# A change to a kernel

A Trainium2 kernel in Tile for eight cores. Each change is traced through the code before it is run; then its result is given, and at the end why.

## The inputs

From the reference program:

~~~python
kernel_name = 'mk_adaln_d1_jaxref_r4_b24731'
~~~

The reference program's inputs, by name, type and shape, before any split over the cores:

~~~text
L0_attn_x: bfloat16 [1, 4096, 256]
L0_attn_Wq: bfloat16 [256, 256]
L0_attn_Wk: bfloat16 [256, 256]
L0_attn_Wv: bfloat16 [256, 256]
L0_attn_Wg: bfloat16 [256, 256]
L0_attn_Wgk1: bfloat16 [256, 16]
L0_attn_Wgk2: bfloat16 [16, 256]
L0_attn_bgk2: bfloat16 [256]
L0_attn_gamma: bfloat16 [256]
L0_attn_beta: bfloat16 [256]
L0_attn_Wout: bfloat16 [256, 256]
L0_ffn_W1: bfloat16 [8, 256, 1024]
L0_ffn_b1: bfloat16 [8, 1024]
L0_ffn_W2: bfloat16 [8, 1024, 256]
L0_ffn_b2: bfloat16 [8, 256]
L0_ffn_Wr: bfloat16 [256, 8]
L0_ffn_br: bfloat16 [8]
L0_c: bfloat16 [1, 256]
L0_wmod: bfloat16 [256, 1536]
~~~

## The kernel

This version passes the check below. Parts that the changes do not touch are left out, as marked.

~~~python
import numpy as np
import ml_dtypes
from contextlib import ExitStack
import concourse.bass as bass
import concourse.tile as tile
from concourse import mybir
F32 = mybir.dt.float32
BF = mybir.dt.bfloat16
ACT = mybir.ActivationFunctionType
ALU = mybir.AluOpType
NPBF = ml_dtypes.bfloat16
GROUPS = [list(range(8))]
NOSYNC = mybir.DependencyInfo(mybir.DependencyClass.NoSync, mybir.DependencyReason.DATA)
SYNC = mybir.DependencyInfo(mybir.DependencyClass.Sync, mybir.DependencyReason.DATA)
CAP = 192
WIN = 128
def input_shard_spec():
    return {"L0_attn_x": (None, ("core_a", "core_b", "hbm"), None)}
def _consts():
    i = np.arange(128)
    ident = np.eye(128)
    causal = (i[:, None] <= i[None, :]).astype(np.float32)
    tri_mid = (causal - 0.5) * (-1.0 / 16)
    strict = (i[:, None] < i[None, :]).astype(np.float32)
    same = (i[:, None] // 16 == i[None, :] // 16).astype(np.float32)
# ... lines 26 to 37 left out
    iota = np.broadcast_to(np.arange(1, CAP + 1)[None, :], (128, CAP))
    up = (np.arange(4)[:, None] // 2 + np.arange(8)[None, :]) % 2 == 0
# ... lines 40 to 44 left out
def _rank_table():
    t = np.zeros((8, 2), np.float32)
    t[1:, 0] = 1.0
    return t
def kernel(tc: tile.TileContext, ins: dict, outs: list) -> None:
# ... lines 50 to 52 left out
    T = x_d.shape[1]
    NT = T // 128
    V, S, G, P, Y = nc.vector, nc.scalar, nc.gpsimd, nc.tensor, nc.sync
    ca_np, cb_np = _consts()
    NA, NB = ca_np.shape[1], cb_np.shape[1]
# ... lines 58 to 61 left out
    pid_v = nc.vector.partition_id()
    state = {"pre": None, "since": []}
    def preload(name):
        p = S.preload_act_table_set(name)
        for i in state["since"]:
            tc.add_manual_dep(p.ins, i.ins.name, NOSYNC, reason="table order")
        if state["pre"] is not None:
            tc.add_manual_dep(p.ins, state["pre"].ins.name, NOSYNC, reason="table order")
        state["pre"], state["since"] = p, []
    def act(*a, **k):
        i = S.activation(*a, **k)
        tc.add_manual_dep(i.ins, state["pre"].ins.name, NOSYNC, reason="table order")
        state["since"].append(i)
        return i
    with ExitStack() as es:
        sb = es.enter_context(tc.sbuf_pool(name="sb", bufs=1))
        wk = es.enter_context(tc.sbuf_pool(name="wk", bufs=2))
        ps = es.enter_context(tc.psum_pool(name="ps", bufs=1))
        def pt(shape, dt, name, tag, bufs):
            return ps.tile(shape, dt, name=name, tag=tag, bufs=bufs)
        tr = lambda shape, dt, name: pt(shape, dt, name, "tr", 2)
        mm = lambda shape, dt, name: pt(shape, dt, name, "mm", 2)
        sct = lambda shape, dt, name: pt(shape, dt, name, "sc", 2)
        acct = lambda shape, dt, name: pt(shape, dt, name, "acc", 2)
        preload("natural_log_exp_and_others")
        kview = lambda n: ins[n][:].rearrange("(k p) n -> p k n", p=128)
        x_sb = sb.tile([128, NT, 256], BF, name="x_sb")
        xv = x_d[0].rearrange("(j p) d -> p j d", p=128)
        Y.dma_start(out=x_sb[:, 0:2, :], in_=xv[:, 0:2, :])
        csta = sb.tile([128, NA], BF, name="csta")
        c_sb = sb.tile([128, 2], BF, name="c_sb")
        S.dma_start(out=c_sb[:], in_=ins["L0_c"][0].rearrange("(k p) -> p k", p=128))
        S.dma_start(out=csta[:], in_=csta_d[:, :])
        Y.dma_start(out=x_sb[:, 2:4, :], in_=xv[:, 2:4, :])
        wmod = sb.tile([128, 2, 1536], BF, name="wmod")
        wm_v = ins["L0_wmod"][:].rearrange("(k p) n -> p k n", p=128)
        Y.dma_start(out=wmod[:, :, 0:512], in_=wm_v[:, :, 0:512])
        wgk1 = sb.tile([128, 2, 16], BF, name="wgk1")
        S.dma_start(out=wgk1[:], in_=kview("L0_attn_Wgk1"))
        wgk2 = sb.tile([17, 256], BF, name="wgk2")
        G.dma_start(out=wgk2[0:16, :], in_=ins["L0_attn_Wgk2"][:, :])
        G.dma_start(out=wgk2[16:17, :], in_=ins["L0_attn_bgk2"][:].unsqueeze(0))
        wq = sb.tile([128, 2, 256], BF, name="wq")
        wkv = sb.tile([128, 2, 512], BF, name="wkv")
        wg = sb.tile([128, 2, 256], BF, name="wg")
        wo = sb.tile([128, 2, 256], BF, name="wo")
# ... lines 108 to 110 left out
        rank_sb = sb.tile([128, 2], F32, name="rank_sb")
        Y.dma_start(out=rank_sb[:], in_=rank_d[bass.ds(pid_y, 1), :].broadcast_to([128, 2]))
        cstb = sb.tile([128, NB], BF, name="cstb")
# ... lines 114 to 117 left out
        rows = sb.tile([68, 128], BF, name="rows")
# ... lines 119 to 121 left out
        wr = sb.tile([128, 2, 8], BF, name="wr")
        Y.dma_start(out=wr[:], in_=kview("L0_ffn_Wr"))
        br = sb.tile([1, 8], BF, name="br")
        Y.dma_start(out=br[:], in_=ins["L0_ffn_br"][:].unsqueeze(0))
        b2 = sb.tile([8, 256], BF, name="b2")
        Y.dma_start(out=b2[:], in_=ins["L0_ffn_b2"][:, :])
        w1 = [sb.tile([128, 2, 1024], BF, name=f"w1_{e}") for e in range(8)]
        w2 = [sb.tile([128, 8, 256], BF, name=f"w2_{e}") for e in range(8)]
        def load_expert(e):
            a = Y.dma_start(out=w1[e][:], in_=ins["L0_ffn_W1"][e].rearrange("(k p) n -> p k n", p=128))
            b = Y.dma_start(out=w2[e][:], in_=ins["L0_ffn_W2"][e].rearrange("(b p) n -> p b n", p=128))
            return a, b
        EARLY = 2
# ... lines 135 to 137 left out
        def cut(t, n):
            nonlocal o0
            o0 += n
            return t[:, o0 - n : o0]
        ident = cut(csta, 128)
        tri_mid = cut(csta, 128)
        same = cut(csta, 128)
# ... lines 145 to 151 left out
        onesm = cut(cstb, 128)
        iota = cut(cstb, CAP)
        sgn = cut(cstb, 32)
        off = cut(cstb, 32)
        ENG = mybir.EngineType
        es.enter_context(manual := ExitStack())
        manual.enter_context(tc.manual_schedule(engines={ENG.PE, ENG.DVE, ENG.Activation, ENG.Pool}))
        warm = sb.tile([128, 512], BF, name="warm")
        V.memset(warm[:], 0.0)
        eps = sb.tile([128, 1], F32, name="eps")
        V.memset(eps[:], 1e-5)
        ones = sb.tile([1, 128], BF, name="ones")
        V.memset(ones[:], 1.0)
        z1T = sb.tile([17, T], BF, name="z1T")
        G.memset(z1T[:], 1.0)
        R = sb.tile([128, 2, 13, 16], BF, name="R")
        G.memset(R[:], 0.0)
        st_in = sb.tile([128, 264], F32, name="st_in")
        G.memset(st_in[:], 0.0)
        lt = sb.tile([128, NT, 32], F32, name="lt")
        G.memset(lt[:], 0.0)
        onesf = sb.tile([128, 128], F32, name="onesf")
        G.memset(onesf[:], 1.0)
        Pms = [sb.tile([128, NT, 2, CAP], BF, name=f"Pm{i}") for i in range(2)]
        Pws = [sb.tile([128, NT, 2, CAP], BF, name=f"Pw{i}") for i in range(2)]
        for t in Pms + Pws:
            G.memset(t[:], 0.0)
        wps = acct([128, 512], F32, "wps")
        def spin(n, w=512):
            for i in range(n):
                P.matmul(wps[:, 0:w], warm[:, 0:128], warm[:, 0:w], start=True, stop=True)
        spin(9)
        def stats(xin, mv):
            st = wk.tile([128, 6], F32, name="st", bufs=4)
            V.bn_stats(st[:], xin)
            V.bn_aggr(mv, st[:])
        def rstd(var, rs):
            act(rs, var, ACT.Ln, bias=eps[:])
            act(rs, rs, ACT.Exp, scale=-0.5)
        mv1 = sb.tile([128, NT, 2], F32, name="mv1")
        rs1 = sb.tile([128, NT], F32, name="rs1")
        sc = sb.tile([128, 2], F32, name="sc")
        act(sc[:], c_sb[:], ACT.Exp, scale=-1.0)
        st1 = sb.tile([128, NT, 6], F32, name="st1")
# ... lines 196 to 203 left out
        scb = sb.tile([128, 2], BF, name="scb")
# ... lines 205 to 207 left out
        xn = sb.tile([128, NT, 256], BF, name="xn")
        def ln_apply(j):
            V.tensor_scalar(xn[:, j, :], x_sb[:, j, :], mv1[:, j, 0:1], rs1[:, j : j + 1], ALU.subtract, ALU.mult)
        def mod_mm(offs):
            mp = tr([128, 2 * len(offs)], F32, "mp")
            for vi, o_ in enumerate(offs):
                for b in range(2):
                    for k in range(2):
                        P.matmul(mp[:, vi * 2 + b : vi * 2 + b + 1], wmod[:, k, o_ + b * 128 : o_ + b * 128 + 128],
                                 scb[:, k : k + 1], start=(k == 0), stop=(k == 1))
            return mp
        def tpose(g):
            tp = tr([128, 2, 2, 128], BF, "tp")
            for i in range(2):
                for k in range(2):
                    P.transpose(tp[:, k, i, :], xn[:, 2 * g + i, k * 128 : k * 128 + 128], ident)
            return tp
        mp = mod_mm((0, 256))
        hT = sb.tile([128, 2, T], BF, name="hT")
        m1 = sb.tile([128, 4], F32, name="m1")
        def h_evac(g, k, tp):
            ts = slice(g * 256, g * 256 + 256)
            if k == 0:
                V.tensor_scalar(hT[:, 0, ts], tp[:, 0].rearrange("p i t -> p (i t)"), m1[:, 2:3], m1[:, 0:1], ALU.mult, ALU.add)
            else:
                S.activation(hT[:, 1, ts], tp[:, 1].rearrange("p i t -> p (i t)"), ACT.Identity, scale=m1[:, 3:4], bias=m1[:, 1:2])
        z1p = mm([16, T], F32, "z1p")
        def z1(g):
            ts = slice(g * 256, g * 256 + 256)
            for k in (0, 1):
                P.matmul(z1p[:, ts], wgk1[:, k, :], hT[:, k, ts], start=(k == 0), stop=(k == 1))
            V.tensor_copy(z1T[0:16, ts], z1p[:, ts])
        def z2(g):
            zp = sct([128, 2, 256], F32, "zp")
            for i in range(2):
                P.matmul(zp[:, i, :], z1T[:, (g * 2 + i) * 128 : (g * 2 + i + 1) * 128], wgk2[:], start=True, stop=True)
            return zp
        def kv_proj(g, w0, tag):
            kp = tag([128, 2, 256], F32, "kp")
            for i in range(2):
                j = g * 2 + i
                for k in range(2):
                    P.matmul(kp[:, i, :], hT[:, k, j * 128 : j * 128 + 128], wkv[:, k, w0 : w0 + 256], start=(k == 0), stop=(k == 1))
            return kp
        tps = []
        for j in range(NT):
            ln_apply(j)
            if j % 2 == 1:
                tps.append(tpose(j // 2))
        V.tensor_copy(m1[:, 0:2], mp[:, 0:2])
        V.tensor_scalar(m1[:, 2:4], mp[:, 2:4], 1.0, None, ALU.add)
        for g in range(2):
            h_evac(g, 0, tps[g])
            h_evac(g, 1, tps[g])
        sp = sb.tile([128, NT, 256], BF, name="sp")
        z1(0)
        z1(1)
        spin(1, 256)
        zp0 = z2(0)
        act(sp[:, 0:2, :], zp0[:], ACT.Softplus, scale=-1.0)
        zp1 = z2(1)
        act(sp[:, 2:4, :], zp1[:], ACT.Softplus, scale=-1.0)
        preload("natural_log_exp_and_others")
        kp0 = kv_proj(0, 0, mm)
        k_sb = sb.tile([128, NT, 256], BF, name="k_sb")
        par = sb.tile([128, 2], F32, name="par")
        V.tensor_copy(par[:], par_b)
        blkf = sb.tile([128, 8], F32, name="blkf")
        V.tensor_copy(blkf[:], blk)
        vmf = sb.tile([128, 16], F32, name="vmf")
        V.tensor_copy(vmf[:], vmask)
        V.tensor_copy(k_sb[:, 0:2, :], kp0[:])
        Ep = sb.tile([128, NT, 256], F32, name="Ep")
        vb = sb.tile([128, NT, 256], BF, name="vb")
        def cum(g):
            gp = sct([128, 2, 256], F32, "gp")
            for i in range(2):
                P.matmul(gp[:, i, :], tri_mid, sp[:, g * 2 + i, :], start=True, stop=True)
            return gp
        gp0 = cum(0)
        kp1 = kv_proj(1, 0, mm)
        V.tensor_copy(k_sb[:, 2:4, :], kp1[:])
        gp1 = cum(1)
        tcol = tr([128, 2, 12], F32, "tcol")
        for b in range(2):
            for j in range(NT):
                P.matmul(tcol[:, b, :], sp[:, j, b * 128 : b * 128 + 128], coef[:, j * 12 : j * 12 + 12],
                         start=(j == 0), stop=(j == NT - 1))
        vp0 = kv_proj(0, 256, acct)
        vp1 = kv_proj(1, 256, acct)
        ecol = sb.tile([128, 2, 12], F32, name="ecol")
        act(ecol[:], tcol[:], ACT.Exp)
        Em0 = wk.tile([128, 2, 256], F32, name="Em")
        act(Em0[:], gp0[:], ACT.Exp, scale=-1.0)
        Em1 = wk.tile([128, 2, 256], F32, name="Em")
        act(Em1[:], gp1[:], ACT.Exp, scale=-1.0)
        G.tensor_tensor(R[:, :, 1:13, :], ecol[:].unsqueeze(3).broadcast_to([128, 2, 12, 16]),
                        vmf[:].unsqueeze(1).unsqueeze(1).broadcast_to([128, 2, 12, 16]), ALU.mult)
        V.scalar_tensor_tensor(vb[:, 0:2, :], Em0[:], 1e30, vp0[:], ALU.min, ALU.mult)
        V.scalar_tensor_tensor(vb[:, 2:4, :], Em1[:], 1e30, vp1[:], ALU.min, ALU.mult)
        kT = sb.tile([128, 2, T], BF, name="kT")
        qT = sb.tile([128, 2, T], BF, name="qT")
        qE = sb.tile([128, 2, NT, 2, 128], BF, name="qE")
        def kq_proj(w_ap, dst):
            kp2 = mm([128, T], F32, "kp2")
            for k in range(2):
                P.matmul(kp2[:], w_ap(k), hT[:, k, :], start=(k == 0), stop=(k == 1))
            S.copy(dst, kp2[:])
        kq_proj(lambda k: wkv[:, k, 0:128], kT[:, 0, :])
        Dc = mm([128, 2, 13, 16], F32, "Dc")
        kvp = tr([128, NT, 2, 2, 16], F32, "kvp")
        for j in range(NT):
            if j == 2:
                P.matmul(Dc[:].rearrange("p b c v -> p (b c v)"), same, R[:].rearrange("p b c v -> p (b c v)"), start=True, stop=True)
            for b in range(2):
                for qd in range(4):
                    c0 = b * 128 + qd * 32
                    P.matmul(kvp[qd * 32 : qd * 32 + 32, j, b].rearrange("p a v -> p (a v)"), k_sb[:, j, c0 : c0 + 32],
                             vb[:, j, c0 : c0 + 32], start=True, stop=True)
        Ds = sb.tile([128, 2, 13, 16], F32, name="Ds")
        S.copy(Ds[:], Dc[:])
        act(Ep[:, 0:2, :], gp0[:], ACT.Exp)
        act(Ep[:, 2:4, :], gp1[:], ACT.Exp)
        kq_proj(lambda k: wkv[:, k, 128:256], kT[:, 1, :])
        kq_proj(lambda k: wq[:, k, 0:128], qT[:, 0, :])
        kq_proj(lambda k: wq[:, k, 128:256], qT[:, 1, :])
        pay = sb.tile([128, 64], F32, name="pay")
        kve = sb.tile([128, NT, 2, 16], F32, name="kve")
        V.tensor_scalar(kve[:], kvp[:, :, :, 0, :], par[:, 0:1], None, ALU.mult)
        d0 = sb.tile([128, 2, 16, NT], F32, name="d0")
        V.tensor_copy(d0[:], Ds[:, :, 0:4, :].rearrange("p b c v -> p b v c"))
        kvx = sb.tile([128, NT, 2, 16], F32, name="kvx")
        V.scalar_tensor_tensor(kvx[:], kvp[:, :, :, 1, :], par[:, 1:2], kve[:], ALU.mult, ALU.add)
        V.tensor_scalar(pay[:, 32:64].rearrange("p (b v) -> p b v", b=2), Ds[:, :, 12, :], rank_sb[:, 0:1], None, ALU.mult)
        d1 = sb.tile([128, 2, 16, NT], F32, name="d1")
        V.tensor_tensor(d1[:], kvx[:].rearrange("p j b v -> p b v j"), Ds[:, :, 8:12, :].rearrange("p b c v -> p b v c"), ALU.mult)
        pre = sb.tile([128, 2, 16, NT], F32, name="pre")
# ... lines 345 to 347 left out
        every = sb.tile([128, 8, 64], F32, name="every")
        with tc.collective(replica_groups=GROUPS, shared_outs=[every[:]], sems=1) as cc:
            (recv,) = cc.sems
            inc = cc.remote_dma_broadcast_einops(every[:], pay[:], remote_sem=recv, repeat="R p f -> S p R f")
            cc.wait_inc(recv, inc, acquire=[every[:]])
        lt_i = V.tensor_tensor(lt[:, 1:NT, :].rearrange("p c (b v) -> p b v c", b=2), pre[:, :, :, 0 : NT - 1],
                               Ds[:, :, 9:12, :].rearrange("p b c v -> p b v c"), ALU.mult)
        for e in range(EARLY, 8):
            for d in load_expert(e):
                tc.add_manual_dep(d.ins, lt_i.ins.name, SYNC, reason="weights after the state exchange")
        for b in range(2):
            qv = qT[:, b, :].rearrange("p (j t) -> p j t", t=128)
            for a in range(2):
                V.tensor_scalar(qE[:, b, :, a, :], qv, par[:, a : a + 1], None, ALU.mult)
        A = sb.tile([128, NT, 4, 4, 128], BF, name="A", tag="big")
        ops = [acct([128, 2, 256], F32, f"op{g}") for g in range(NT // 2)]
        def score(j, qd):
            r0 = qd * 32
            sps = sct([128, 2, 2, 128], F32, "sps")
            for b in range(2):
                P.matmul(sps[:, b].rearrange("p a t -> p (a t)"), kT[r0 : r0 + 32, b, j * 128 : j * 128 + 128],
                         qE[r0 : r0 + 32, b, j, :, :].rearrange("p a t -> p (a t)"), start=True, stop=True)
            sv = sps[:].rearrange("p b a t -> p (b a) t")
            if qd % 2 == 1:
                raw = wk.tile([128, 4, 128], BF, name="raw", bufs=3)
                S.copy(raw[:], sv)
                G.affine_select(A[:, j, qd], raw[:], [[0, 4], [1, 128]], ALU.is_ge, 0.0, base=0, channel_multiplier=-1)
            else:
                V.tensor_tensor(A[:, j, qd], sv, causal.unsqueeze(1).broadcast_to([128, 4, 128]), ALU.mult)
        def av(j):
            for qd in range(4):
                for b in range(2):
                    for a in range(2):
                        h = b * 8 + qd * 2 + a
                        P.matmul(ops[j // 2][:, j % 2, h * 16 : h * 16 + 16], A[:, j, qd, b * 2 + a, :], vb[:, j, h * 16 : h * 16 + 16],
                                 start=(j % 2 == 0 and qd == 0 and b == 0 and a == 0), stop=False, skip_group_check=True)
        mp = mod_mm((768, 1024, 512, 1280))
        m2 = sb.tile([128, 8], F32, name="m2")
        V.tensor_copy(m2[:], mp[:])
        V.tensor_scalar(m2[:, 2:4], m2[:, 2:4], 1.0, None, ALU.add)
        g1 = sb.tile([128, 4], F32, name="g1")
        V.tensor_scalar(g1[:], m2[:, 4:8], 0.0, 2.0, ALU.is_ge, ALU.mult)
        gq = sb.tile([128, 4], F32, name="gq")
        V.scalar_tensor_tensor(gq[:], m2[:, 4:8], -1.0, m2[:, 4:8], ALU.mult, ALU.max)
        ths, gbf = [], []
        gpps = []
        for b in range(2):
            gpp = mm([128, T], F32, "gpp")
            for k in range(2):
                P.matmul(gpp[:], wg[:, k, b * 128 : b * 128 + 128], hT[:, k, :], start=(k == 0), stop=(k == 1))
            gpps.append(gpp)
        score(0, 0)
        score(0, 1)
        for b in range(2):
            th = wk.tile([128, T], F32, name="th")
            act(th[:], gpps[b][:], ACT.Exp, scale=-1.0)
            gc = wk.tile([128, T], BF, name="gc")
            S.copy(gc[:], gpps[b][:])
            ths.append(th)
            gbf.append(gc)
        V.tensor_scalar(gq[:], gq[:], 0.25, None, ALU.max)
        V.scalar_tensor_tensor(g1[:], g1[:], -1.0, gq[:], ALU.add, ALU.mult)
        dgf = sb.tile([128, 4, 128], F32, name="dgf")
        for i in range(4):
            G.tensor_scalar(dgf[:, i, :], ident, g1[:, i : i + 1], None, ALU.mult)
        score(0, 2)
        score(0, 3)
        cols = sb.tile([128, 68], F32, name="cols")
        cp = tr([128, 68], BF, "cp")
        P.transpose(cp[:], rows[:], ident[0:68, 0:68])
        V.tensor_copy(cols[:], cp[:])
        gbp = tr([128, 512], F32, "gbp")
        P.matmul(gbp[:], onesf[:], dgf[:].rearrange("p i f -> p (i f)"), start=True, stop=True)
        evt = sb.tile([128, 64, 8], F32, name="evt")
        V.tensor_copy(evt[:], every[:].rearrange("p r c -> p c r"))
        ef = evt[:].rearrange("p c r -> p (c r)")
        V.tensor_tensor_scan(st_in[:, 1:257], ef[:, 256:512], ef[:, 0:256], 0.0, ALU.mult, ALU.add)
        for b in range(2):
            V.tensor_scalar(ths[b][:], ths[b][:], 1e30, None, ALU.min)
        sS = sb.tile([128, 32], F32, name="sS")
        V.tensor_scalar(sS[:].unsqueeze(2), st_in[:, 0:256].rearrange("p (v r) -> p v r", r=8)[:, :, bass.ds(pid_v, 1)],
                        rank_sb[:, 0:1], None, ALU.mult)
        score(1, 0)
        score(1, 1)
        gab = sb.tile([128, 2, 256], F32, name="gab")
        S.copy(gab[:].rearrange("p i f -> p (i f)"), gbp[:])
        gb_b = gab[:, 1, :]
        for b in range(2):
            act(ths[b][:], ths[b][:], ACT.Ln, bias=1.0)
        sd = sb.tile([128, NT, 32], F32, name="sd")
        V.tensor_tensor(sd[:].rearrange("p c (b v) -> p c b v", b=2), Ds[:, :, 4:8, :].rearrange("p b c v -> p c b v"),
                        sS[:].rearrange("p (b v) -> p b v", b=2).unsqueeze(1).broadcast_to([128, NT, 2, 16]), ALU.mult)
        score(1, 2)
        V.tensor_tensor(sd[:], sd[:], lt[:], ALU.add)
        Sm = sb.tile([128, NT, 2, 8, 16], BF, name="Sm")
        blk_b = blkf[:].unsqueeze(1).unsqueeze(3).broadcast_to([128, 2, 8, 16])
        def expand(j, eng):
            eng.tensor_tensor(Sm[:, j], sd[:, j, :].rearrange("p (b v) -> p b v", b=2).unsqueeze(2).broadcast_to([128, 2, 8, 16]),
                              blk_b, ALU.mult)
        av(0)
        score(1, 3)
        wga = sb.tile([128, 2, 256], BF, name="wga")
        for k in range(2):
            G.tensor_tensor(wga[:, k, :], wo[:, k, :], gab[:, 0, :], ALU.mult)
        expand(0, V)
        expand(1, G)
        sg = sb.tile([128, 2, T], BF, name="sg")
        for b in range(2):
            sig = wk.tile([128, T], BF, name="sig")
            act(sig[:], ths[b][:], ACT.Exp, scale=-1.0)
            V.tensor_tensor(sg[:, b, :], sig[:], gbf[b][:], ALU.mult)
        wos = sb.tile([128, 2, 256], BF, name="wos")
        wob = sb.tile([128, 2, 256], BF, name="wob")
        for k in range(2):
            S.activation(wos[:, k, :], wga[:, k, :], ACT.Copy, scale=cols[:, 64 + k : 65 + k])
            S.activation(wob[:, k, :], wga[:, k, :], ACT.Copy, scale=cols[:, 66 + k : 67 + k])
        score(2, 0)
        score(2, 1)
        av(1)
        x2 = sb.tile([128, NT, 256], F32, name="x2")
        xn2 = sb.tile([128, NT, 256], BF, name="xn2")
        scs = sb.tile([128, NT, 8], F32, name="scs")
        mx = sb.tile([128, NT, 8], F32, name="mx")
        M = sb.tile([128, NT, 8], BF, name="M")
        Msg = sb.tile([128, NT, 8], BF, name="Msg")
        mv2 = sb.tile([128, NT, 2, 2], F32, name="mv2")
        rs2 = sb.tile([128, NT, 2], F32, name="rs2")
        nm2 = sb.tile([128, NT], F32, name="nm2")
        C = [dict() for _ in range(NT)]
        def s_state(j):
            if j == 1:
                score(2, 2)
                score(2, 3)
                expand(2, V)
                expand(3, G)
            if j == 2:
                av(2)
                for qd in range(4):
                    score(3, qd)
            if j == 3:
                av(3)
            for b in range(2):
                for a in range(2):
                    P.matmul(ops[j // 2][:, j % 2, b * 128 : b * 128 + 128], qE[:, b, j, a, :],
                             Sm[:, j, b].rearrange("p h v -> p (h v)"), start=False, stop=(j % 2 == 1 and b == 1 and a == 1),
                             skip_group_check=True)
        def s_o(j):
            o = wk.tile([128, 256], F32, name="o")
            V.scalar_tensor_tensor(o[:], Ep[:, j, :], 1e30, ops[j // 2][:, j % 2, :], ALU.min, ALU.mult)
            C[j]["o"] = o
            stats(o[:], mv2[:, j, 0, :])
            rstd(mv2[:, j, 0, 1:2], rs2[:, j, 0:1])
        def s_on(j):
            on = wk.tile([128, 256], BF, name="on")
            V.tensor_scalar(on[:], C[j]["o"][:], mv2[:, j, 0, 0:1], rs2[:, j, 0:1], ALU.subtract, ALU.mult)
            op2 = tr([128, 2, 128], BF, "op2")
            for k in range(2):
                P.transpose(op2[:, k, :], on[:, k * 128 : k * 128 + 128], ident)
            C[j]["op2"] = op2
        def s_y(j):
            pr = (mm if j % 2 == 0 else sct)([128, 256], F32, "pr")
            P.matmul(pr[:], ident, x_sb[:, j, :], start=True, stop=False)
            for k in range(2):
                P.matmul(pr[:], sg[:, k, j * 128 : j * 128 + 128], wob[:, k, :], start=False, stop=False)
            yT = wk.tile([128, 2, 128], BF, name="yT")
            V.tensor_tensor(yT[:], C[j]["op2"][:], sg[:, :, j * 128 : j * 128 + 128], ALU.mult)
            for k in range(2):
                P.matmul(pr[:], yT[:, k, :], wos[:, k, :], start=False, stop=(k == 1))
            C[j]["pr"] = pr
        def s_st2(j):
            stats(C[j]["pr"][:], mv2[:, j, 1, :])
            rstd(mv2[:, j, 1, 1:2], rs2[:, j, 1:2])
        def s_xn2(j):
            V.tensor_scalar(nm2[:, j : j + 1], mv2[:, j, 1, 0:1], rs2[:, j, 1:2], -1.0, ALU.mult, ALU.mult)
            S.activation(xn2[:, j, :], C[j]["pr"][:], ACT.Identity, scale=rs2[:, j, 1:2], bias=nm2[:, j : j + 1])
            S.copy(x2[:, j, :], C[j]["pr"][:])
            hp2 = tr([128, 2, 128], BF, "hp2")
            for k in range(2):
                P.transpose(hp2[:, k, :], xn2[:, j, k * 128 : k * 128 + 128], ident)
            C[j]["hp2"] = hp2
        def s_rt(j):
            x2T = wk.tile([128, 2, 128], BF, name="x2T")
            S.copy(x2T[:], C[j]["hp2"][:])
            scp = tr([128, 8], F32, "scp")
            for i in range(2):
                for k in range(2):
                    P.matmul(scp[:], x2T[:, k, :], wr2[:, i, k, :], start=(i == 0 and k == 0), stop=False)
            for i in range(2):
                P.matmul(scp[:], ones[:], brf[:, i, :], start=False, stop=(i == 1))
            C[j]["scp"] = scp
        def s_m(j):
            V.max(mx[:, j, :], C[j]["scp"][:])
            V.tensor_copy(scs[:, j, :], C[j]["scp"][:])
        wrf = sb.tile([128, 2, 8], F32, name="wrf")
        wr2 = sb.tile([128, 2, 2, 8], BF, name="wr2")
# ... lines 543 to 546 left out
        sbc = sb.tile([128, 2, 2], BF, name="sbc")
        G.tensor_copy(sbc[:, 0, :], m2[:, 0:2])
        G.tensor_tensor(sbc[:, 1, :], m2[:, 0:2], sbc[:, 0, :], ALU.subtract)
        b2g = sb.tile([8, 256], BF, name="b2g")
        G.tensor_tensor(b2g[:], b2[:], gab[0:8, 1, :], ALU.mult)
        def router_bias():
            brp = tr([1, 8], F32, "brp")
            for k in range(2):
                for i in range(2):
                    P.matmul(brp[:], sbc[:, i, k : k + 1], wr[:, k, :], start=(k == 0 and i == 0), stop=False)
            P.matmul(brp[:], ones[:, 0:1], br[:], start=False, stop=True)
            V.tensor_copy(brf[:, 0, :], brp[:])
            V.tensor_tensor(brf[:, 1, :], brp[:], brf[:, 0, :], ALU.subtract)
        brf = sb.tile([1, 2, 8], BF, name="brf")
        stages = [s_state, s_o, s_on, s_y, s_st2, s_xn2, s_rt, s_m]
        for step in range(len(stages) + NT - 1):
            if step == 5:
                router_bias()
            for j in range(NT):
                if 0 <= step - j < len(stages):
                    stages[step - j](j)
        preload("gelu_apprx_tanh_and_others")
        V.tensor_tensor(M[:], scs[:], mx[:, :, 1:2].broadcast_to([128, NT, 8]), ALU.is_ge)
        V.tensor_tensor(Msg[:], M[:], sgn.rearrange("p (j e) -> p j e", j=NT), ALU.mult)
        tot = tr([128, 4, 8], F32, "tot")
        P.matmul(tot[:, 0:2, :], strict, M[:, 2:4, :], start=True, stop=False, skip_group_check=True)
        P.matmul(tot[:, 1, :], onesm, M[:, 2, :], start=False, stop=False, skip_group_check=True)
        for j in range(2):
            P.matmul(tot[:, 0:2, :], onesm, M[:, j : j + 1, :].broadcast_to([128, 2, 8]), start=False, stop=False, skip_group_check=True)
        pos = tr([128, NT, 8], F32, "pos")
        pf = pos[:].rearrange("p j e -> p (j e)")
        P.matmul(pf, strict, Msg[:].rearrange("p j e -> p (j e)"), start=True, stop=False, skip_group_check=True)
        P.matmul(pf, ident, off, start=False, stop=False, skip_group_check=True)
        for h in range(2):
            P.matmul(pos[:, 2 * h + 1, :], onesm, Msg[:, 2 * h, :], start=False, stop=(h == 1), skip_group_check=True)
        Mv = sb.tile([128, NT, 8], F32, name="Mv")
        G.tensor_copy(Mv[:, 0:2, :], M[:, 0:2, :])
        V.scalar_tensor_tensor(Mv[:, 2:4, :], tot[:, 0:2, :], float(CAP), M[:, 2:4, :], ALU.is_lt, ALU.mult)
        q1 = sb.tile([128, NT, 8], F32, name="q1")
        V.tensor_tensor(q1[:], pos[:], Mv[:], ALU.mult)
        def win(j, a):
            o_ = 0 if (j // 2 + a) % 2 == 0 else CAP - WIN
            return slice(o_, o_ + WIN)
        def build(pr_, a):
            for j in range(NT):
                e = pr_ * 2 + a
                V.tensor_scalar(Pms[pr_ % 2][:, j, a, win(j, a)], iota[:, win(j, a)], q1[:, j, e : e + 1], None, ALU.is_equal)
        def build_w(pr_, a):
            for j in range(NT):
                e = pr_ * 2 + a
                V.tensor_scalar(Pws[pr_ % 2][:, j, a, win(j, a)], iota[:, win(j, a)], q1[:, j, e : e + 1], wgt[:, j, e : e + 1],
                                ALU.is_equal, ALU.mult)
        hgs, hids, PTs, ys = {}, {}, {}, {}
        def gather(pr_, a):
            hgp = tr([128, 2, CAP], F32, "hgp")
            for k in range(2):
                for j in range(NT):
                    P.matmul(hgp[:, k, win(j, a)], xn2[:, j, k * 128 : k * 128 + 128], Pms[pr_ % 2][:, j, a, win(j, a)],
                             start=(j == 0), stop=(j == NT - 1), skip_group_check=True)
            hg = wk.tile([128, 2, CAP], BF, name="hg", bufs=3)
            V.tensor_scalar(hg[:, 0, :], hgp[:, 0, :], m2[:, 2:3], m2[:, 0:1], ALU.mult, ALU.add)
            if pr_ == 0:
                S.activation(hg[:, 1, :], hgp[:, 1, :], ACT.Identity, scale=m2[:, 3:4], bias=m2[:, 1:2])
            else:
                V.tensor_scalar(hg[:, 1, :], hgp[:, 1, :], m2[:, 3:4], m2[:, 1:2], ALU.mult, ALU.add)
            hgs[pr_ * 2 + a] = hg
        def up(e, b):
            if b == 0:
                hids[e] = wk.tile([128, 8, CAP], BF, name="hid", bufs=4)
            hg, hid = hgs[e], hids[e]
            hp = mm([128, 2, CAP], F32, "hp")
            for i in range(2):
                for k in range(2):
                    P.matmul(hp[:, i, :], w1[e][:, k, (b + i) * 128 : (b + i + 1) * 128], hg[:, k, :], start=(k == 0), stop=(k == 1))
            for i in range(2):
                act(hid[:, b + i, :], hp[:, i, :], ACT.Gelu_apprx_tanh, bias=cols[:, e * 8 + b + i : e * 8 + b + i + 1])
        def rows_of(s):
            return range(2, 4) if s == 1 else range(NT)
        def ptrans(pr_, s):
            Pf = Pws[pr_ % 2][:].rearrange("p j a c -> p j (a c)")
            ptp = tr([128, NT, 128], BF, "ptp")
            for j in rows_of(s):
                P.transpose(ptp[:, j, :], Pf[:, j, s * 128 : s * 128 + 128], ident)
            PT = wk.tile([128, NT, 128], BF, name="PT", bufs=4)
            jl = slice(rows_of(s)[0], NT)
            V.tensor_copy(PT[:, jl, :], ptp[:, jl, :])
            PTs[s] = PT
        def down(pr_, s):
# ... lines 635 to 645 left out
            y = wk.tile([128, 256], BF, name="y", bufs=3)
            V.tensor_tensor(y[:], yp[:], gb_b, ALU.mult)
            ys[s] = y
        def scatter(pr_, s):
            for j in rows_of(s):
                last = pr_ == 3 and ((j < 2 and s == 2) or (j >= 2 and s == 1))
                P.matmul(accs[j // 2][:, j % 2, :], PTs[s][:, j, :], ys[s][:], start=False, stop=last, skip_group_check=True)
        build(0, 0)
        gather(0, 0)
        build(0, 1)
        dlt = sb.tile([128, NT, 1], F32, name="dlt")
        V.tensor_tensor(dlt[:], mx[:, :, 0:1], mx[:, :, 1:2], ALU.subtract)
        act(dlt[:], dlt[:], ACT.Tanh, scale=0.5)
        up(0, 0)
        gather(0, 1)
        wA = sb.tile([128, NT, 2], F32, name="wA")
        V.tensor_scalar(wA[:, :, 0:1], dlt[:], 0.5, 0.5, ALU.mult, ALU.add)
        V.tensor_scalar(wA[:, :, 1:2], dlt[:], -0.5, 0.5, ALU.mult, ALU.add)
        top1 = sb.tile([128, NT, 8], F32, name="top1")
        V.tensor_tensor(top1[:], scs[:], mx[:, :, 0:1].broadcast_to([128, NT, 8]), ALU.is_ge)
        up(0, 2)
        w_t = sb.tile([128, NT, 8], F32, name="w_t")
        V.tensor_tensor(w_t[:], M[:], top1[:], ALU.subtract)
        V.tensor_tensor(w_t[:], w_t[:], wA[:, :, 1:2].broadcast_to([128, NT, 8]), ALU.mult)
        V.tensor_tensor(top1[:], top1[:], wA[:, :, 0:1].broadcast_to([128, NT, 8]), ALU.mult)
        wgt = sb.tile([128, NT, 8], F32, name="wgt")
        V.tensor_tensor(wgt[:], w_t[:], top1[:], ALU.add)
        wbf = sb.tile([128, NT, 8], BF, name="wbf")
        V.tensor_copy(wbf[:], wgt[:])
        build_w(0, 0)
        build(1, 0)
        up(0, 4)
        gather(1, 0)
        up(0, 6)
        build_w(0, 1)
        build(1, 1)
        wTp = sct([8, NT, 128], BF, "wTp")
        for j in range(NT):
            P.transpose(wTp[:, j, :], wbf[:, j, :], ident)
        wT = sb.tile([8, NT, 128], BF, name="wT")
        V.tensor_copy(wT[:], wTp[:])
        accs = [acct([128, 2, 256], F32, f"acc{i}") for i in range(2)]
        fin = sb.tile([128, NT, 256], BF, name="fin")
        up(1, 0)
        for j in range(NT):
            P.matmul(accs[j // 2][:, j % 2, :], wT[:, j, :], b2g[:], start=(j % 2 == 0), stop=False, skip_group_check=True)
        up(1, 2)
        ptrans(0, 0)
        up(1, 4)
        ptrans(0, 2)
        gather(1, 1)
        up(1, 6)
        for pr_ in range(4):
            e1 = pr_ * 2 + 2
            U = (lambda i: up(e1 + i // 4, (i % 4) * 2)) if pr_ < 3 else (lambda i: None)
# ... lines 701 to 733 left out
        allf = sb.tile([128, 8, NT * 256], BF, name="allf", tag="big")
# ... lines 735 to 742 left out
~~~

## The check

Each version is built for the chip and then run in the instruction-level simulator with its race detector on. The run must end, and the outputs must be finite and agree with the reference within bounds. A version can fail by a data race, a semaphore race, a deadlock, NaN or inf, wrong values, a read of memory that it has not written, or a refusal by the build. The simulator fills memory that was never written with NaN and refuses most reads of bytes that still belong to an earlier tile. Tile gives a tile its slot at its first write; tiles of one tag take their slots in the order in which the code first writes them, while other ready work may be reordered; a deadlock over slots is found when the kernel is built. The race detector takes semaphore waits and drains, with what follows from them, as order. Queue order serves between TensorE's matmuls and transposes, except in the row-tile case below; on another engine it does not order a compute instruction's write after an earlier compute instruction's read, whatever the distance. It also counts as data races, when nothing orders them, two engines on one PSUM bank and 32-partition quadrant, reads included; two matmuls from different row tiles of one tiling mode into one bank and quadrant; and two Pool instructions in which different Q7 cores both read or both write the same 16 partitions, the cores being counted from each operand's start partition. A wait on an engine's compute instruction covers its earlier compute instructions. Most reads of SBUF or PSUM bytes last written under another tensor's name are refused, padding included.

## Change 1, to the kernel above

~~~diff
--- before.py
+++ after.py
@@ -180,7 +180,7 @@
         def spin(n, w=512):
             for i in range(n):
                 P.matmul(wps[:, 0:w], warm[:, 0:128], warm[:, 0:w], start=True, stop=True)
-        spin(9)
+        spin(10)
         def stats(xin, mv):
             st = wk.tile([128, 6], F32, name="st", bufs=4)
             V.bn_stats(st[:], xin)
@@ -217,26 +217,24 @@
                                  scb[:, k : k + 1], start=(k == 0), stop=(k == 1))
             return mp
         def tpose(g):
-            tp = tr([128, 2, 2, 128], BF, "tp")
+            tp = [tag([128, 2, 128], BF, "tp") for tag in (tr, sct)]
             for i in range(2):
                 for k in range(2):
-                    P.transpose(tp[:, k, i, :], xn[:, 2 * g + i, k * 128 : k * 128 + 128], ident)
+                    P.transpose(tp[k][:, i, :], xn[:, 2 * g + i, k * 128 : k * 128 + 128], ident)
             return tp
         mp = mod_mm((0, 256))
         hT = sb.tile([128, 2, T], BF, name="hT")
         m1 = sb.tile([128, 4], F32, name="m1")
-        def h_evac(g, k, tp):
+        def h_evac(g, tp):
             ts = slice(g * 256, g * 256 + 256)
-            if k == 0:
-                V.tensor_scalar(hT[:, 0, ts], tp[:, 0].rearrange("p i t -> p (i t)"), m1[:, 2:3], m1[:, 0:1], ALU.mult, ALU.add)
-            else:
-                S.activation(hT[:, 1, ts], tp[:, 1].rearrange("p i t -> p (i t)"), ACT.Identity, scale=m1[:, 3:4], bias=m1[:, 1:2])
-        z1p = mm([16, T], F32, "z1p")
+            V.tensor_scalar(hT[:, 0, ts], tp[0][:].rearrange("p i t -> p (i t)"), m1[:, 2:3], m1[:, 0:1], ALU.mult, ALU.add)
+            S.activation(hT[:, 1, ts], tp[1][:].rearrange("p i t -> p (i t)"), ACT.Identity, scale=m1[:, 3:4], bias=m1[:, 1:2])
         def z1(g):
             ts = slice(g * 256, g * 256 + 256)
+            z1p = mm([16, 256], F32, "z1p")
             for k in (0, 1):
-                P.matmul(z1p[:, ts], wgk1[:, k, :], hT[:, k, ts], start=(k == 0), stop=(k == 1))
-            V.tensor_copy(z1T[0:16, ts], z1p[:, ts])
+                P.matmul(z1p[:], wgk1[:, k, :], hT[:, k, ts], start=(k == 0), stop=(k == 1))
+            V.tensor_copy(z1T[0:16, ts], z1p[:])
         def z2(g):
             zp = sct([128, 2, 256], F32, "zp")
             for i in range(2):
@@ -249,20 +247,22 @@
                 for k in range(2):
                     P.matmul(kp[:, i, :], hT[:, k, j * 128 : j * 128 + 128], wkv[:, k, w0 : w0 + 256], start=(k == 0), stop=(k == 1))
             return kp
+        spin(2)
         tps = []
         for j in range(NT):
             ln_apply(j)
             if j % 2 == 1:
                 tps.append(tpose(j // 2))
-        V.tensor_copy(m1[:, 0:2], mp[:, 0:2])
-        V.tensor_scalar(m1[:, 2:4], mp[:, 2:4], 1.0, None, ALU.add)
+                spin(1, 384)
+            if j == 0:
+                V.tensor_copy(m1[:, 0:2], mp[:, 0:2])
+                V.tensor_scalar(m1[:, 2:4], mp[:, 2:4], 1.0, None, ALU.add)
         for g in range(2):
-            h_evac(g, 0, tps[g])
-            h_evac(g, 1, tps[g])
+            h_evac(g, tps[g])
+            z1(g)
+            spin(1, 256)
+        spin(1, 256)
         sp = sb.tile([128, NT, 256], BF, name="sp")
-        z1(0)
-        z1(1)
-        spin(1, 256)
         zp0 = z2(0)
         act(sp[:, 0:2, :], zp0[:], ACT.Softplus, scale=-1.0)
         zp1 = z2(1)
@@ -284,16 +284,16 @@
             for i in range(2):
                 P.matmul(gp[:, i, :], tri_mid, sp[:, g * 2 + i, :], start=True, stop=True)
             return gp
-        gp0 = cum(0)
         kp1 = kv_proj(1, 0, mm)
         V.tensor_copy(k_sb[:, 2:4, :], kp1[:])
+        gp0 = cum(0)
+        vp0 = kv_proj(0, 256, acct)
         gp1 = cum(1)
         tcol = tr([128, 2, 12], F32, "tcol")
         for b in range(2):
             for j in range(NT):
                 P.matmul(tcol[:, b, :], sp[:, j, b * 128 : b * 128 + 128], coef[:, j * 12 : j * 12 + 12],
                          start=(j == 0), stop=(j == NT - 1))
-        vp0 = kv_proj(0, 256, acct)
         vp1 = kv_proj(1, 256, acct)
         ecol = sb.tile([128, 2, 12], F32, name="ecol")
         act(ecol[:], tcol[:], ACT.Exp)
@@ -314,7 +314,8 @@
                 P.matmul(kp2[:], w_ap(k), hT[:, k, :], start=(k == 0), stop=(k == 1))
             S.copy(dst, kp2[:])
         kq_proj(lambda k: wkv[:, k, 0:128], kT[:, 0, :])
-        Dc = mm([128, 2, 13, 16], F32, "Dc")
+        kq_proj(lambda k: wq[:, k, 0:128], qT[:, 0, :])
+        Dc = tr([128, 2, 13, 16], F32, "Dc")
         kvp = tr([128, NT, 2, 2, 16], F32, "kvp")
         for j in range(NT):
             if j == 2:
@@ -329,8 +330,14 @@
         act(Ep[:, 0:2, :], gp0[:], ACT.Exp)
         act(Ep[:, 2:4, :], gp1[:], ACT.Exp)
         kq_proj(lambda k: wkv[:, k, 128:256], kT[:, 1, :])
-        kq_proj(lambda k: wq[:, k, 0:128], qT[:, 0, :])
         kq_proj(lambda k: wq[:, k, 128:256], qT[:, 1, :])
+        mp2 = mod_mm((768, 1024, 512, 1280))
+        gpps = []
+        for b in range(2):
+            gpp = mm([128, T], F32, "gpp")
+            for k in range(2):
+                P.matmul(gpp[:], wg[:, k, b * 128 : b * 128 + 128], hT[:, k, :], start=(k == 0), stop=(k == 1))
+            gpps.append(gpp)
         pay = sb.tile([128, 64], F32, name="pay")
         kve = sb.tile([128, NT, 2, 16], F32, name="kve")
         V.tensor_scalar(kve[:], kvp[:, :, :, 0, :], par[:, 0:1], None, ALU.mult)
@@ -363,7 +370,7 @@
         ops = [acct([128, 2, 256], F32, f"op{g}") for g in range(NT // 2)]
         def score(j, qd):
             r0 = qd * 32
-            sps = sct([128, 2, 2, 128], F32, "sps")
+            sps = (mm if qd % 2 == 1 else sct)([128, 2, 2, 128], F32, "sps")
             for b in range(2):
                 P.matmul(sps[:, b].rearrange("p a t -> p (a t)"), kT[r0 : r0 + 32, b, j * 128 : j * 128 + 128],
                          qE[r0 : r0 + 32, b, j, :, :].rearrange("p a t -> p (a t)"), start=True, stop=True)
@@ -381,23 +388,7 @@
                         h = b * 8 + qd * 2 + a
                         P.matmul(ops[j // 2][:, j % 2, h * 16 : h * 16 + 16], A[:, j, qd, b * 2 + a, :], vb[:, j, h * 16 : h * 16 + 16],
                                  start=(j % 2 == 0 and qd == 0 and b == 0 and a == 0), stop=False, skip_group_check=True)
-        mp = mod_mm((768, 1024, 512, 1280))
-        m2 = sb.tile([128, 8], F32, name="m2")
-        V.tensor_copy(m2[:], mp[:])
-        V.tensor_scalar(m2[:, 2:4], m2[:, 2:4], 1.0, None, ALU.add)
-        g1 = sb.tile([128, 4], F32, name="g1")
-        V.tensor_scalar(g1[:], m2[:, 4:8], 0.0, 2.0, ALU.is_ge, ALU.mult)
-        gq = sb.tile([128, 4], F32, name="gq")
-        V.scalar_tensor_tensor(gq[:], m2[:, 4:8], -1.0, m2[:, 4:8], ALU.mult, ALU.max)
         ths, gbf = [], []
-        gpps = []
-        for b in range(2):
-            gpp = mm([128, T], F32, "gpp")
-            for k in range(2):
-                P.matmul(gpp[:], wg[:, k, b * 128 : b * 128 + 128], hT[:, k, :], start=(k == 0), stop=(k == 1))
-            gpps.append(gpp)
-        score(0, 0)
-        score(0, 1)
         for b in range(2):
             th = wk.tile([128, T], F32, name="th")
             act(th[:], gpps[b][:], ACT.Exp, scale=-1.0)
@@ -405,65 +396,83 @@
             S.copy(gc[:], gpps[b][:])
             ths.append(th)
             gbf.append(gc)
+        m2 = sb.tile([128, 8], F32, name="m2")
+        V.tensor_copy(m2[:], mp2[:])
+        score(0, 0)
+        score(0, 1)
+        V.tensor_scalar(m2[:, 2:4], m2[:, 2:4], 1.0, None, ALU.add)
+        g1 = sb.tile([128, 4], F32, name="g1")
+        V.tensor_scalar(g1[:], m2[:, 4:8], 0.0, 2.0, ALU.is_ge, ALU.mult)
+        gq = sb.tile([128, 4], F32, name="gq")
+        V.scalar_tensor_tensor(gq[:], m2[:, 4:8], -1.0, m2[:, 4:8], ALU.mult, ALU.max)
         V.tensor_scalar(gq[:], gq[:], 0.25, None, ALU.max)
-        V.scalar_tensor_tensor(g1[:], g1[:], -1.0, gq[:], ALU.add, ALU.mult)
-        dgf = sb.tile([128, 4, 128], F32, name="dgf")
-        for i in range(4):
-            G.tensor_scalar(dgf[:, i, :], ident, g1[:, i : i + 1], None, ALU.mult)
         score(0, 2)
         score(0, 3)
+        V.scalar_tensor_tensor(g1[:], g1[:], -1.0, gq[:], ALU.add, ALU.mult)
+        ghl = sb.tile([128, 2, 4], BF, name="ghl")
+        V.tensor_copy(ghl[:, 0, :], g1[:])
+        V.tensor_tensor(ghl[:, 1, :], g1[:], ghl[:, 0, :], ALU.subtract)
+        dgf = sb.tile([128, 8, 128], BF, name="dgf")
+        V.tensor_tensor(dgf[:], ident.unsqueeze(1).broadcast_to([128, 8, 128]),
+                        ghl[:].rearrange("p h i -> p (h i)").unsqueeze(2).broadcast_to([128, 8, 128]), ALU.mult)
+        score(1, 0)
+        score(1, 1)
+        evt = sb.tile([128, 64, 8], F32, name="evt")
+        V.tensor_copy(evt[:], every[:].rearrange("p r c -> p c r"))
+        ef = evt[:].rearrange("p c r -> p (c r)")
+        for b in range(2):
+            V.tensor_scalar(ths[b][:], ths[b][:], 1e30, None, ALU.min)
+        for b in range(2):
+            act(ths[b][:], ths[b][:], ACT.Ln, bias=1.0)
+        V.tensor_tensor_scan(st_in[:, 1:257], ef[:, 256:512], ef[:, 0:256], 0.0, ALU.mult, ALU.add)
+        score(1, 2)
+        score(1, 3)
+        sS = sb.tile([128, 32], F32, name="sS")
+        V.tensor_scalar(sS[:].unsqueeze(2), st_in[:, 0:256].rearrange("p (v r) -> p v r", r=8)[:, :, bass.ds(pid_v, 1)],
+                        rank_sb[:, 0:1], None, ALU.mult)
+        gbp = tr([128, 512], F32, "gbp")
+        for h in range(2):
+            P.matmul(gbp[:], onesm, dgf[:, h * 4 : h * 4 + 4, :].rearrange("p i f -> p (i f)"), start=(h == 0), stop=(h == 1))
+        gab = sb.tile([128, 2, 256], F32, name="gab")
+        S.copy(gab[:].rearrange("p i f -> p (i f)"), gbp[:])
+        gb_b = gab[:, 1, :]
+        av(0)
         cols = sb.tile([128, 68], F32, name="cols")
         cp = tr([128, 68], BF, "cp")
         P.transpose(cp[:], rows[:], ident[0:68, 0:68])
-        V.tensor_copy(cols[:], cp[:])
-        gbp = tr([128, 512], F32, "gbp")
-        P.matmul(gbp[:], onesf[:], dgf[:].rearrange("p i f -> p (i f)"), start=True, stop=True)
-        evt = sb.tile([128, 64, 8], F32, name="evt")
-        V.tensor_copy(evt[:], every[:].rearrange("p r c -> p c r"))
-        ef = evt[:].rearrange("p c r -> p (c r)")
-        V.tensor_tensor_scan(st_in[:, 1:257], ef[:, 256:512], ef[:, 0:256], 0.0, ALU.mult, ALU.add)
-        for b in range(2):
-            V.tensor_scalar(ths[b][:], ths[b][:], 1e30, None, ALU.min)
-        sS = sb.tile([128, 32], F32, name="sS")
-        V.tensor_scalar(sS[:].unsqueeze(2), st_in[:, 0:256].rearrange("p (v r) -> p v r", r=8)[:, :, bass.ds(pid_v, 1)],
-                        rank_sb[:, 0:1], None, ALU.mult)
-        score(1, 0)
-        score(1, 1)
-        gab = sb.tile([128, 2, 256], F32, name="gab")
-        S.copy(gab[:].rearrange("p i f -> p (i f)"), gbp[:])
-        gb_b = gab[:, 1, :]
-        for b in range(2):
-            act(ths[b][:], ths[b][:], ACT.Ln, bias=1.0)
+        score(2, 0)
+        score(2, 1)
         sd = sb.tile([128, NT, 32], F32, name="sd")
         V.tensor_tensor(sd[:].rearrange("p c (b v) -> p c b v", b=2), Ds[:, :, 4:8, :].rearrange("p b c v -> p c b v"),
                         sS[:].rearrange("p (b v) -> p b v", b=2).unsqueeze(1).broadcast_to([128, NT, 2, 16]), ALU.mult)
-        score(1, 2)
+        V.tensor_copy(cols[:], cp[:])
         V.tensor_tensor(sd[:], sd[:], lt[:], ALU.add)
         Sm = sb.tile([128, NT, 2, 8, 16], BF, name="Sm")
         blk_b = blkf[:].unsqueeze(1).unsqueeze(3).broadcast_to([128, 2, 8, 16])
         def expand(j, eng):
             eng.tensor_tensor(Sm[:, j], sd[:, j, :].rearrange("p (b v) -> p b v", b=2).unsqueeze(2).broadcast_to([128, 2, 8, 16]),
                               blk_b, ALU.mult)
-        av(0)
-        score(1, 3)
         wga = sb.tile([128, 2, 256], BF, name="wga")
         for k in range(2):
             G.tensor_tensor(wga[:, k, :], wo[:, k, :], gab[:, 0, :], ALU.mult)
+        score(2, 2)
+        score(2, 3)
+        av(1)
         expand(0, V)
-        expand(1, G)
+        expand(1, V)
         sg = sb.tile([128, 2, T], BF, name="sg")
+        sigs = []
         for b in range(2):
             sig = wk.tile([128, T], BF, name="sig")
             act(sig[:], ths[b][:], ACT.Exp, scale=-1.0)
-            V.tensor_tensor(sg[:, b, :], sig[:], gbf[b][:], ALU.mult)
+            sigs.append(sig)
+        V.tensor_tensor(sg[:, 0, :], sigs[0][:], gbf[0][:], ALU.mult)
+        V.tensor_tensor(sg[:, 1, :], sigs[1][:], gbf[1][:], ALU.mult)
         wos = sb.tile([128, 2, 256], BF, name="wos")
         wob = sb.tile([128, 2, 256], BF, name="wob")
         for k in range(2):
-            S.activation(wos[:, k, :], wga[:, k, :], ACT.Copy, scale=cols[:, 64 + k : 65 + k])
-            S.activation(wob[:, k, :], wga[:, k, :], ACT.Copy, scale=cols[:, 66 + k : 67 + k])
-        score(2, 0)
-        score(2, 1)
-        av(1)
+            G.tensor_scalar(wos[:, k, :], wga[:, k, :], cols[:, 64 + k : 65 + k], None, ALU.mult)
+            G.tensor_scalar(wob[:, k, :], wga[:, k, :], cols[:, 66 + k : 67 + k], None, ALU.mult)
         x2 = sb.tile([128, NT, 256], F32, name="x2")
         xn2 = sb.tile([128, NT, 256], BF, name="xn2")
         scs = sb.tile([128, NT, 8], F32, name="scs")
@@ -475,17 +484,6 @@
         nm2 = sb.tile([128, NT], F32, name="nm2")
         C = [dict() for _ in range(NT)]
         def s_state(j):
-            if j == 1:
-                score(2, 2)
-                score(2, 3)
-                expand(2, V)
-                expand(3, G)
-            if j == 2:
-                av(2)
-                for qd in range(4):
-                    score(3, qd)
-            if j == 3:
-                av(3)
             for b in range(2):
                 for a in range(2):
                     P.matmul(ops[j // 2][:, j % 2, b * 128 : b * 128 + 128], qE[:, b, j, a, :],
@@ -558,14 +556,48 @@
             V.tensor_copy(brf[:, 0, :], brp[:])
             V.tensor_tensor(brf[:, 1, :], brp[:], brf[:, 0, :], ALU.subtract)
         brf = sb.tile([1, 2, 8], BF, name="brf")
-        stages = [s_state, s_o, s_on, s_y, s_st2, s_xn2, s_rt, s_m]
-        for step in range(len(stages) + NT - 1):
-            if step == 5:
-                router_bias()
-            for j in range(NT):
-                if 0 <= step - j < len(stages):
-                    stages[step - j](j)
+        s_state(0)
+        s_state(1)
+        s_o(0)
+        score(3, 0)
+        score(3, 1)
+        expand(2, V)
+        s_o(1)
+        score(3, 2)
+        score(3, 3)
+        av(2)
+        router_bias()
+        s_on(0)
+        expand(3, V)
+        av(3)
+        s_state(2)
+        s_state(3)
+        s_on(1)
+        s_y(0)
+        s_o(2)
+        s_y(1)
+        s_st2(0)
+        s_o(3)
+        s_st2(1)
+        s_on(2)
+        s_xn2(0)
+        s_y(2)
+        s_xn2(1)
+        s_on(3)
+        s_rt(0)
+        s_st2(2)
+        s_y(3)
+        s_m(0)
+        s_rt(1)
+        s_xn2(2)
+        s_st2(3)
+        s_m(1)
+        s_rt(2)
+        s_xn2(3)
+        s_m(2)
+        s_rt(3)
         preload("gelu_apprx_tanh_and_others")
+        s_m(3)
         V.tensor_tensor(M[:], scs[:], mx[:, :, 1:2].broadcast_to([128, NT, 8]), ALU.is_ge)
         V.tensor_tensor(Msg[:], M[:], sgn.rearrange("p (j e) -> p j e", j=NT), ALU.mult)
         tot = tr([128, 4, 8], F32, "tot")
@@ -587,10 +619,10 @@
         def win(j, a):
             o_ = 0 if (j // 2 + a) % 2 == 0 else CAP - WIN
             return slice(o_, o_ + WIN)
-        def build(pr_, a):
+        def build(pr_, a, eng=V):
             for j in range(NT):
                 e = pr_ * 2 + a
-                V.tensor_scalar(Pms[pr_ % 2][:, j, a, win(j, a)], iota[:, win(j, a)], q1[:, j, e : e + 1], None, ALU.is_equal)
+                eng.tensor_scalar(Pms[pr_ % 2][:, j, a, win(j, a)], iota[:, win(j, a)], q1[:, j, e : e + 1], None, ALU.is_equal)
         def build_w(pr_, a):
             for j in range(NT):
                 e = pr_ * 2 + a
@@ -650,51 +682,51 @@
             for j in rows_of(s):
                 last = pr_ == 3 and ((j < 2 and s == 2) or (j >= 2 and s == 1))
                 P.matmul(accs[j // 2][:, j % 2, :], PTs[s][:, j, :], ys[s][:], start=False, stop=last, skip_group_check=True)
-        build(0, 0)
+        build(0, 0, V)
         gather(0, 0)
-        build(0, 1)
+        build(1, 0, G)
+        build(0, 1, V)
         dlt = sb.tile([128, NT, 1], F32, name="dlt")
         V.tensor_tensor(dlt[:], mx[:, :, 0:1], mx[:, :, 1:2], ALU.subtract)
         act(dlt[:], dlt[:], ACT.Tanh, scale=0.5)
         up(0, 0)
         gather(0, 1)
+        build(1, 1, G)
+        top1 = sb.tile([128, NT, 8], F32, name="top1")
+        V.tensor_tensor(top1[:], scs[:], mx[:, :, 0:1].broadcast_to([128, NT, 8]), ALU.is_ge)
         wA = sb.tile([128, NT, 2], F32, name="wA")
         V.tensor_scalar(wA[:, :, 0:1], dlt[:], 0.5, 0.5, ALU.mult, ALU.add)
         V.tensor_scalar(wA[:, :, 1:2], dlt[:], -0.5, 0.5, ALU.mult, ALU.add)
-        top1 = sb.tile([128, NT, 8], F32, name="top1")
-        V.tensor_tensor(top1[:], scs[:], mx[:, :, 0:1].broadcast_to([128, NT, 8]), ALU.is_ge)
         up(0, 2)
         w_t = sb.tile([128, NT, 8], F32, name="w_t")
         V.tensor_tensor(w_t[:], M[:], top1[:], ALU.subtract)
+        V.tensor_tensor(top1[:], top1[:], wA[:, :, 0:1].broadcast_to([128, NT, 8]), ALU.mult)
         V.tensor_tensor(w_t[:], w_t[:], wA[:, :, 1:2].broadcast_to([128, NT, 8]), ALU.mult)
-        V.tensor_tensor(top1[:], top1[:], wA[:, :, 0:1].broadcast_to([128, NT, 8]), ALU.mult)
         wgt = sb.tile([128, NT, 8], F32, name="wgt")
         V.tensor_tensor(wgt[:], w_t[:], top1[:], ALU.add)
+        up(0, 4)
+        build_w(0, 0)
         wbf = sb.tile([128, NT, 8], BF, name="wbf")
         V.tensor_copy(wbf[:], wgt[:])
-        build_w(0, 0)
-        build(1, 0)
-        up(0, 4)
-        gather(1, 0)
         up(0, 6)
         build_w(0, 1)
-        build(1, 1)
         wTp = sct([8, NT, 128], BF, "wTp")
         for j in range(NT):
             P.transpose(wTp[:, j, :], wbf[:, j, :], ident)
         wT = sb.tile([8, NT, 128], BF, name="wT")
+        up(1, 0)
+        ptrans(0, 0)
         V.tensor_copy(wT[:], wTp[:])
         accs = [acct([128, 2, 256], F32, f"acc{i}") for i in range(2)]
         fin = sb.tile([128, NT, 256], BF, name="fin")
-        up(1, 0)
+        up(1, 2)
         for j in range(NT):
             P.matmul(accs[j // 2][:, j % 2, :], wT[:, j, :], b2g[:], start=(j % 2 == 0), stop=False, skip_group_check=True)
-        up(1, 2)
-        ptrans(0, 0)
+        gather(1, 0)
         up(1, 4)
         ptrans(0, 2)
+        up(1, 6)
         gather(1, 1)
-        up(1, 6)
         for pr_ in range(4):
             e1 = pr_ * 2 + 2
             U = (lambda i: up(e1 + i // 4, (i % 4) * 2)) if pr_ < 3 else (lambda i: None)
~~~

### Trace

1. Hunks in order.
   - `spin(10)`, `spin(2)` and short spins: more writes to `wps` (tag acc).
   - `tpose`: two tiles, one in tr and one in sc; `h_evac` evacuates both.
   - `z1`: its own `z1p` per g (mm).
   - m1 copies move to j==0.
   - `gp0` and `vp0` move; the `qT[:, 0]` projection moves up; `Dc` goes mm→tr.
   - `mp2` and the gpps move up.
   - Odd scores go sc→mm.
   - The gate row becomes a bf16 hi/lo pair (`ghl`, `dgf` [128,8,128] BF) and `onesm` replaces `onesf`.
   - `gbp` now precedes `cp`; `expand` runs on V; `wos`/`wob` move to Pool.
   - The stage loop becomes a hand list.
   - `build(1, *)` goes to Pool; the FFN prologue is reordered.
   - `_consts`, `down` and the loop middle are partly left out, so their contents are not judged.

2. Front PSUM. PE, DVE, Activation and Pool follow code order under `manual_schedule`, so a slot stall kills only if the freeing read sits behind something that needs the stalled write. The tr first writes are mp, tp0[0], tp1[0], tcol, kvp, Dc, mp2. tp1[0] takes mp's bank, which is freed by the m1 copies. On V those come after `ln_apply(0)` and ahead of `ln_apply(3)`, which feeds tp1. They need only `mp`, issued earlier on PE, so there is no cycle. In sc the order is tp0[1], tp1[1], zp0, zp1, gp0, gp1. zp0 waits for the S Identity of g=0 and gp0 waits for the first Softplus; both come earlier.

3. mm in front: z1p(0), z1p(1), kp0, kp1, kT0, qT0, kT1, qT1, gpp0, gpp1. kp0 needs the `z1T` copy of g=0, and kT1 needs the S copy of kT0, which precedes the Ds copy. Every freeing read is earlier on its own engine. acc holds wps, then vp0 in the other bank, then vp1 in wps's bank after the last printed spin, which is before `z2(0)`. This is consistent.

4. Is `Dc` in tr a trap? `kvp` is first written at j=0 and `Dc` at j==2, so kvp takes tp1[0]'s bank and Dc takes tcol's, freed by `act(ecol[:], tcol[:], ACT.Exp)`. Dc also needs R, which Pool makes from ecol; no later PE work is involved. `mp2` then wants Dc's bank (S copy to Ds) or kvp's (V reads kve, kvx). Those reads need only earlier matmuls, `par` and `Ds`, so PE waits and resumes.

5. gpps hold both mm banks. Score(0,1) needs one back. S runs qT1 copy, th0, gc0, th1, gc1, then raw(0,1), so the bank is free before the reader that depends on it. Odd scores then alternate on two mm banks, freed by `S.copy(raw[:], sv)`; even scores alternate on two sc banks, freed by V. `raw` has three slots, freed by Pool's affine_select in the same order.
   Row tiles: (0,1) uses rows 32–63 and (1,1) reuses its bank with the same row group. (0,3) uses rows 96–127 in the other bank. Where an allocation crosses row groups, the evacuation read stands between the two matmuls and Tile waits on it. No conflict follows.

6. The V stall at `evt` waits for the exchange. Does anything earlier in the exchange depend on PE work behind that stall? `pay` comes from kvx/Ds, all before. S's Ln waits for V's min, and V's min needs only th. Score(1,2) waits in sc for V's score(0,2), which is before evt. Closed.

7. Gate row values: ghl is [h,i], flattened to h*4+i. `dgf[:, h * 4 : h * 4 + 4, :]` gives the hi part, then the lo part. The two matmuls accumulate over 512 fp32 columns, one full bank, with start only at h=0. Column i*128+f receives hi+lo of g1[f,i] if `onesm` is all ones. Its definition is left out, but `tot` and `pos` use it as a whole-block count. Residual error is about 2^-17, harmless. dgf stays 2048 bytes per partition.
   tr: gbp and cp take banks freed by the Dc/kvp reads and by the m2 copy; all are earlier.

8. Pool `wos`: inputs wga (BF) and `cols[:, 64 + k : 65 + k]` (F32 [128,1]) lie in SBUF. cols is copied by V before that. No PSUM operand reaches Pool, as the Trainium skill's PSUM page requires. wga needs gab from S after gbp, which is earlier.

9. op banks: av(0) starts op0 and av(1) and s_state(0), s_state(1) accumulate; only then does `s_o(0)` read. op1 is started by av(2), then av(3), s_state(2), s_state(3). The start flag clears only its own bank's bits, before any other write to that bank. Each `Sm[:, j]` is expanded before its s_state: expand(2) after s_o(0), expand(3) before av(3). Good.

10. tr through the stages, PE order: brp, op2_0, op2_1, op2_2, hp2_0, hp2_1, op2_3, scp0, scp1, hp2_2, scp2, hp2_3, scp3. Suspicion: at op2_3, hp2_0 and hp2_1 are both live, and their reads come later in the code.
    - op2_3 waits for hp2_0's read, x2T0 on S. S before it holds xn2_1 and x2_1, which need pr1 and nm1; V has nm1 before on3. S is not waiting on op2_3, so x2T0 runs.
    - scp0 then needs hp2_1's bank (x2T1) or op2_3's (yT3). S order is x2T0, rstd st2_2, x2T1; st2_2 on V needs pr2, which PE issued before hp2_1. So it runs. The `x2T` tag has two slots, enough for x2T0 and x2T1.
    - scp1 takes op2_3's bank after yT3 on V, which follows on3 and st2_2.
    - hp2_2 takes scp0's bank after m0, which follows yT3. xn2_2 needs nm2 of j=2, right after m0.
    - scp2 takes scp1's bank after m1; V before it has st2_3, needing pr3, already issued on PE after scp0.
    - hp2_3 takes hp2_2's bank after x2T2; x2T2 reuses x2T0's slot, free after rt0.
    - scp3 takes scp2's bank after m2.
    No cycle arises.

11. Other stage tags: `o` two slots: o2 follows on0's read, o3 follows on1's. `on` and `yT`: on2 needs the op2_0 transposes, yT2 needs pr0's matmuls, both earlier. pr0/pr2 use mm and pr1/pr3 use sc after the last scores, whose readers precede. brf is written in router_bias before s_rt(0). The gelu preload follows every rstd and only V work (s_m(3)) lies behind it.

12. FFN prologue: `build(1, 0, G)` writes `Pms[1]` after Pool's own memset; iota and q1 are in SBUF. is_equal on Pool is a new pairing there; the Trainium skill does not say it is refused. w_t reads the unscaled top1 before top1 is multiplied; wgt is complete before build_w(0,0). ptrans(0,0) and (0,2) follow both build_w calls. tr order hgp, hgp, ptp, hgp, ptp, hgp: each consumer is on V or S right after. hg has three slots; hg3 reuses hg0, last read by up(0,6). V copies PT before wT, and PE issues wTp before ptp, so there is no cycle. accs take op0/op1 banks after the s_o reads.

13. Weighing: the riskiest access is op2_3 into hp2_0's bank, closed by `S.copy(x2T[:], C[j]["hp2"][:])` on an engine that does not wait for it. Left over are is_equal on Pool and unseen lines. The forecast is a pass.

Verdict before the run: it passes the check (chance of passing: 81 in 100).

### Result

The version passed the check.

## Why change 1 passed

A near version deadlocked:

~~~text
concourse.bass_interp.DeadlockException: Deadlock detected!
Tile brp_726 (needed by I-727, InstMatmult from kernel.py::554) is waiting for a slot of tag 'tr' of pool 'ps' (bufs=2); all of that tag's slots are held by op2_693, op2_723.
If the tiles on a line above must be live at the same time, raise bufs= for their tag or give some of them another tag.
Core 0, ins I-728, InstMatmult from kernel.py::554 deadlocked waiting for instruction I-727, InstMatmult from kernel.py::554 to start in instruction I-728
Core 0, ins I-729, InstMatmult from kernel.py::554 deadlocked waiting for instruction I-728, InstMatmult from kernel.py::554 to start in instruction I-729
[cut]
~~~

From that version to this one:

~~~diff
--- before.py
+++ after.py
@@ -567,4 +567,5 @@
         score(3, 3)
         av(2)
+        router_bias()
         s_on(0)
         expand(3, V)
@@ -573,5 +574,4 @@
         s_state(3)
         s_on(1)
-        router_bias()
         s_y(0)
         s_o(2)
~~~

The place most easily broken is `router_bias()`. Its `brp` takes one of two `tr` slots, and on Vector the copy `V.tensor_copy(brf[:, 0, :], brp[:])` runs in code order under `manual_schedule`. Here the call stands before `s_on(0)`, so the earlier `tr` tiles are `gbp` and `cp`. They are freed by `S.copy(gab...)` and `V.tensor_copy(cols[:], cp[:])`, both earlier in the code. `brp` gets a slot, both Vector reads of `brp` run, and `s_on(1)` can later reuse that slot.

The near version called it after `s_on(1)`. The message gives the state: `brp_726` waits for `tr` (bufs=2), held by `op2_693` and `op2_723`, the tiles of `s_on(0)` and `s_on(1)`, since no other `op2` is written before that call. The readers that free them are the `yT` multiplies of `s_y(0)` and `s_y(1)`, which stand after the `brf` copy on Vector. That copy waits for `brp`, and `brp` waits for one of those multiplies, so the cycle closes. The rule comes from the message and the check's text: a tile gets its slot at first write, and a two-slot tag cannot hold a third live tile. From `brp` on, each printed `tr` tile takes a slot freed by a reader that does not wait on that tile. The fault is found at build, so no program would reach a chip.

The trace in hindsight. No run contradicts the forecast, but the decisive place was passed over. Step 10 puts `brp` first in the `tr` order, which is right, yet never asks which slots it waits for or who reads it; step 13 names "op2_3 into hp2_0's bank" as riskiest instead. Its walk from `op2_3` to `scp3` holds on recount.

Step 11's "only V work (s_m(3)) lies behind it" holds only of the stage calls and is false of the code as a whole: PE matmuls `tot` and `pos`, the Pool copy of `Mv` and later Activation work also follow the preload.

Step 7 leaned on the left-out `onesm`; step 12 on is_equal being legal on Pool. The pass settles both for the build and simulator only.

To carry over. When hand-ordering stages under a manual schedule, check for each tile of a two-slot PSUM tag that the readers freeing its slots are not queued behind that tile's own reader on the same engine.
